# A change to a kernel

A Trainium2 kernel in raw Bass. Each change is traced through the code before it is run; then its result is given, and at the end why.

## The inputs

From the reference program:

~~~python
kernel_name = 'mk_conv_preact_d2_conv_nchw128_r4_5c31e9'
~~~

The reference program's inputs, by name, type and shape:

~~~text
x: float32 [4, 32, 64, 64]
L0_conv_conv_a_w: float32 [16, 32, 3, 3]
L0_conv_conv_a_b: float32 [16]
L0_conv_conv_b_w: float32 [16, 32, 3, 3]
L0_conv_conv_b_b: float32 [16]
L0_conv_bn_a_gamma: float32 [16]
L0_conv_bn_a_beta: float32 [16]
L0_conv_bn_a_mean: float32 [16]
L0_conv_bn_a_var: float32 [16]
L0_conv_bn_b_gamma: float32 [16]
L0_conv_bn_b_beta: float32 [16]
L0_conv_bn_b_mean: float32 [16]
L0_conv_bn_b_var: float32 [16]
L0_conv_att_a_w: float32 [1, 18, 1, 1]
L0_conv_att_a_b: float32 [1]
L0_conv_att_b_w: float32 [1, 18, 1, 1]
L0_conv_att_b_b: float32 [1]
L0_conv_att_bn_a_gamma: float32 [1]
L0_conv_att_bn_a_beta: float32 [1]
L0_conv_att_bn_a_mean: float32 [1]
L0_conv_att_bn_a_var: float32 [1]
L0_conv_att_bn_b_gamma: float32 [1]
L0_conv_att_bn_b_beta: float32 [1]
L0_conv_att_bn_b_mean: float32 [1]
L0_conv_att_bn_b_var: float32 [1]
L0_conv_attn_a_w: float32 [1, 4, 3, 3]
L0_conv_attn_b_w: float32 [1, 4, 3, 3]
L0_conv_scale1: float32 []
L0_conv_scale2: float32 []
L1_conv_offset_w: float32 [18, 32, 3, 3]
L1_conv_offset_b: float32 [18]
L1_conv_mod_w: float32 [9, 32, 3, 3]
L1_conv_mod_b: float32 [9]
L1_conv_weight: float32 [32, 32, 3, 3]
L1_conv_bias: float32 [32]
L1_conv_gamma: float32 [32]
L1_conv_beta: float32 [32]
~~~

## The kernel

This version passes the check below. Parts that the changes do not touch are left out, as marked.

~~~python
import concourse.bass as bass
from concourse import mybir
from contextlib import ExitStack
import itertools
import numpy as np
B, C, H, W = 4, 32, 64, 64
NPIX = H * W
KK = 9
BR = C // 2
P128 = B * C
PAD_T = 2
XR, XC = H + 6, W + 2
AR = H + 2
CH_ROWS = 8
NCH = H // CH_ROWS
HH = H // 2
NQ = HH // CH_ROWS
NT = B * HH
NOFF = 27
NCOL = B * NOFF
ATT_ROWS = KK * B * 2
POS_ROWS = KK * 4
MAP_ROWS = ATT_ROWS + POS_ROWS
IMLEN = H * AR
NATT = B * 2
NPOS = 4
GRP_ROWS = 3 * C
NPART = 3
NXP = NPART * B
SELK = NXP * 2 + 2
KW = KK * C
G3 = 3 * C
GW = KK * G3
ZPIECE = 10
ZLEAD = 6
ZSLOTS = HH + ZLEAD
KEPT = 14
X_ENDS = (0, 2, 4, 6, 7, 8)
BR_EPS, ATT_EPS, GN_EPS, BN_EPS = 1e-3, 1e-5, 1e-5, 1e-5
BANK = 512
CREDIT = 4
V_CB, V_GAMMA, V_BETA, V_MEAN, V_VAR, V_ATTW, V_SCALE, V_DBIAS, V_DGAMMA, V_DBETA = range(10)
A_WGH, A_WGW, A_B, A_GAMMA, A_BETA, A_MEAN, A_VAR = range(7)
def conv_deform_kernel(nc, d, scratch, out):
    f32 = mybir.dt.float32
    bf16 = mybir.dt.bfloat16
    ALU = mybir.AluOpType
    ACT = mybir.ActivationFunctionType
    AX = mybir.AxisListType
    ds = bass.ds
    ctx = ExitStack()
    with ctx:
        def sb(name, shape, dt=f32):
            return ctx.enter_context(nc.sbuf_tensor(name, shape, dt))
        def sem(name):
            return ctx.enter_context(nc.semaphore(name))
        x_sb = sb("x_sb", [P128, NPIX])
        xpad = sb("xpad", [P128, XR, XC])
        vec = sb("vec", [P128, 10])
# ... lines 60 to 75 left out
        hy = sb("hy", [P128, HH * B * KK, 3])
        wzp = sb("wzp", [P128, 2, KW], bf16)
        hx = sb("hx", [P128, 4, KK, W])
        dist = hx[:, :, :, :].rearrange("p a k x -> p a (k x)")
# ... lines 80 to 89 left out
        far_s = sb("far_s", [P128, C])
        zreg = sb("zreg", [P128, ZSLOTS, KW])
        preg = sb("preg", [P128, KK * HH * W], bf16)
        areg = sb("areg", [P128, 2 * B * CH_ROWS * XC])
        wreg = sb("wreg", [P128, NPIX // 2])
        sreg = sb("sreg", [P128, ZSLOTS * P128 // 2])
        w0 = wreg[0:3 * C, 0:3 * C].rearrange("p (x o) -> p x o", x=3)
        def xrep_of(flat):
            return flat[0:3 * C, :].rearrange("p (b n) -> p b n", b=B)
        REP = B * CH_ROWS * XC
        free_p = preg[:, 2 * NPIX:2 * NPIX + 4 * REP].bitcast(f32)
        xrep_homes = (hx[:, :, :, :].rearrange("p a k x -> p (a k x)")[:, 0:REP],
                      zreg[:, :, :].rearrange("p a n -> p (a n)")[:, 0:REP], areg[:, 0:REP])
        xrep = [xrep_of(v) for v in (
            hx[:, :, :, :].rearrange("p a k x -> p (a k x)")[:, 0:REP],
            prod[:, :, :].rearrange("p a n -> p (a n)")[:, 0:REP],
            offs[:, :, :].rearrange("p y n -> p (y n)")[:, 0:REP],
            hy[:, :, :].rearrange("p n r -> p (n r)")[:, 0:REP],
            areg[:, 0:REP], areg[:, REP:2 * REP],
            free_p[:, 0:REP], free_p[:, REP:2 * REP])]
        xrep2 = [xrep_of(v) for v in (xrep_homes[i] for i in (0, 1, 2, 0, 1, 2, 1, 2))]
        REUSES = (None, None, None, 0, 1, 2, 4, 5)
        blkm = wreg[0:GRP_ROWS, KK * P128:(KK + 2) * P128].rearrange("p (s m) -> p s m", s=2)
        mapw = wreg[0:GRP_ROWS, (KK + 2) * P128:(KK + 5) * P128].rearrange("p (x m) -> p x m", x=3)
        tpart = wreg[:, :].bitcast(bf16)
        far_x = wreg[:, 0:6 * P128].rearrange("p (i k m) -> p i k m", i=2, k=3)
        far_z = wreg[:, 6 * P128:6 * P128 + 2 * KW].rearrange("p (i k o) -> p k i o", i=2, k=KK)
        far_p = wreg[:, 6 * P128 + 2 * KW:6 * P128 + 4 * KW].rearrange("p (k i o) -> p k i o", k=KK, i=2)
        offc = sreg[:, 0:2 * BANK].rearrange("p (u n) -> p u n", u=2)
        woff = sreg[0:GRP_ROWS, 2 * BANK:2 * BANK + 3 * C].rearrange("p (x o) -> p x o", x=3)
        xs_sb = sreg[:, 0:ZSLOTS * P128 // 2].bitcast(bf16)
        z_sb = zreg
        zflat = zreg[:, :, :].rearrange("p a n -> p (a n)")
        attrep = zflat[0:GRP_ROWS, 0:AR * AR].rearrange("p (r x) -> p r x", x=AR)
        wz_rep = zflat[:, 2 * AR * AR:2 * AR * AR + KW]
        wz_rest = zflat[:, 2 * AR * AR + KW:2 * AR * AR + 2 * KW]
        wz_parts = zflat[:, 2 * AR * AR + 2 * KW:2 * AR * AR + 3 * KW + KW // 2].bitcast(bf16)\
            .rearrange("p (q n) -> p q n", q=3)
        xparts = zflat[:, ZSLOTS * KW - NPART * ZSLOTS * W:ZSLOTS * KW].bitcast(bf16)\
            .rearrange("p (q n) -> p q n", q=NPART)
        xrest = prod[:, :, :].rearrange("p a n -> p (a n)")[:, HH * B * KK:HH * B * KK + ZPIECE * P128]
        far_tab = zflat[:, NPIX:NPIX + B * KW + 2 * B * P128]
        wz_far = far_tab[:, 0:B * KW].rearrange("p (b n) -> p b n", b=B)
        sel_far = far_tab[0:SELK, B * KW:].bitcast(bf16).rearrange("p (e n) -> p e n", n=P128)
        out_t = zflat[:, 0:NPIX]
        f_sb = preg[:, 0:2 * NPIX].bitcast(f32)
        px = preg[0:SELK, :].rearrange("p (k n) -> p k n", k=KK)
        acc = areg[:, 0:NPIX].rearrange("p (y b o) -> p y b o", y=HH, b=B)
        parts = areg[:, REP:REP + HH * NPART * B * KK // 2].bitcast(bf16)\
            .rearrange("p (y k q b) -> p y k q b", y=HH, k=KK, q=NPART)
        sig = dist[:, 0:2, 0:BANK]
        bstats = dist[:, 0, 0:NCH * 6].rearrange("p (c s) -> p c s", s=6)
        hyt = prod[:, :, :].rearrange("p a n -> p (a n)")[:, 0:HH * B * KK]
        ps = ctx.enter_context(nc.psum_tensor("ps", [P128, 8 * BANK], f32))
        x_loaded = [sem(f"x_loaded{i}") for i in range(len(X_ENDS) - 1)]
        xrep_ready = [sem(f"xrep_ready{c}") for c in range(NCH)]
        xrep_last = [sem(f"xrep_last{c}") for c in range(NCH)]
        zeroed = sem("zeroed")
        w0_loaded = sem("w0_loaded")
        params_loaded = sem("params_loaded")
        map_loaded = sem("map_loaded")
        late_loaded = sem("late_loaded")
        vchain = sem("vchain")
        st_ready = sem("st_ready")
        pool_turns = sem("pool_turns")
        load_turns = sem("load_turns")
        pe_turns = sem("pe_turns")
        warmed = sem("warmed")
        warm_in = sem("warm_in")
        root_in = sem("root_in")
        root_done = sem("root_done")
        x1_ready = sem("x1_ready")
# ... lines 162 to 179 left out
        hx_ready = sem("hx_ready")
        rep2_ready = [sem(f"rep2_ready{c}") for c in range(NCH)]
        rep2_last = [sem(f"rep2_last{c}") for c in range(NCH)]
        cv_ready = sem("cv_ready")
        cv_saved = sem("cv_saved")
        split_low = sem("split_low")
        xparts_low = sem("xparts_low")
        folded = sem("folded")
        far_zeroed = sem("far_zeroed")
        far_loaded = sem("far_loaded")
        off_ready = sem("off_ready")
        off_saved = sem("off_saved")
        parts_ready = sem("parts_ready")
        tp_ready = sem("tp_ready")
        tp_saved = sem("tp_saved")
        px_ready = sem("px_ready")
        mod_ready = sem("mod_ready")
        hya_ready = sem("hya_ready")
        hy_ready = sem("hy_ready")
        quarter_link = sem("quarter_link")
        split = sem("split")
        wz_loaded = sem("wz_loaded")
        wzp_ready = sem("wzp_ready")
        xparts_ready = sem("xparts_ready")
        xparts_stored = sem("xparts_stored")
        xs_loaded = sem("xs_loaded")
        zrow_made = sem("zrow_made")
        zrow_saved = sem("zrow_saved")
        lead_made = sem("lead_made")
        lead_saved = sem("lead_saved")
        dist_made = sem("dist_made")
        dist_ready = sem("dist_ready")
        g_ready = sem("g_ready")
        g_used = sem("g_used")
        acc_ready = sem("acc_ready")
        acc_final = sem("acc_final")
        outt_made = sem("outt_made")
        outt_saved = sem("outt_saved")
        bst_ready = sem("bst_ready")
        bmean_ready = sem("bmean_ready")
        bvar_in = sem("bvar_in")
        bvar_ready = sem("bvar_ready")
        bnc_ready = sem("bnc_ready")
        relu_ready = sem("relu_ready")
        res_ready = sem("res_ready")
        stored = sem("stored")
        reach_in = sem("reach_in")
        reach_t = sem("reach_t")
        reach_col = sem("reach_col")
        reach_row = sem("reach_row")
        reach_read = sem("reach_read")
        reach_ready = sem("reach_ready")
        far_staged = sem("far_staged")
        far_zmade = sem("far_zmade")
        far_zsaved = sem("far_zsaved")
        far_made = sem("far_made")
        far_used = sem("far_used")
        far_turns = sem("far_turns")
        offv = offs[:, :, :].rearrange("p y (b j k) -> p y b j k", b=B, j=3)
        oy_v, ox_v, mod_v = (offv[:, :, :, j, :] for j in range(3))
        def per_tile(ap):
            return ap.rearrange("p (y b k) -> p y b k", y=HH, b=B)
        HALF = W // 2
        ZH = KW // 2
        def dist_ps(bank):
            return ps[:, bank * BANK:(bank + 2) * BANK].rearrange("p (h n) -> p h n", h=2)[:, :, 0:KK * HALF]
        def zt_ps(bank):
            return ps[:, bank * BANK:(bank + 2) * BANK].rearrange("p (h n) -> p h n", h=2)\
                [:, :, KK * HALF:KK * HALF + ZH]
        PAIR_BANKS = (0, 2)
        TAPS = (range(0, BANK // G3), range(BANK // G3, KK))
        def g_ps(u, h):
            at = (4 + 2 * u + h) * BANK
            return ps[:, at:at + len(TAPS[h]) * G3].rearrange("p (k r o) -> p k r o", r=3, o=C)
        tp_ps = ps[0:NPART * B * KK, 4 * BANK:5 * BANK].bitcast(bf16)
        far_ps = [ps[:, (2 + h) * BANK:(2 + h) * BANK + len(TAPS[h]) * 2 * C]
                  .rearrange("p (k i o) -> p k i o", i=2, o=C) for h in range(2)]
        def z_ps(u, bank=6):
            return ps[:, (bank + u) * BANK:(bank + u) * BANK + KW]
        LEAD_BANKS = (0, 0, 2, 2, 0, 0)
        def pair(row):
            return xpad[:, ds(row, 2, step=HH), :]
        def col(i, n=P128):
            return small[0:n, i:i + 1]
        MV, RSTD, BS, BB, MV2, RSTD2, MVB, SQ, MEANB, DB, SC, SH, T0, T1 = \
            0, 2, 3, 4, 5, 7, 8, 10, 11, 12, 14, 15, 16, 17
        ROOT_IN, ROOT_OUT, ROOT_TMP = 40, 44, 48
        PX_DMAS = KK
        NLATE = 3 + B + 4
        NREP = C * 3
        REPLEN = CH_ROWS * XC
        LOADS = [(q * CH_ROWS + (ZLEAD if q else 0), (q + 1) * CH_ROWS + ZLEAD) for q in range(NQ)]
        PIECES = [(q * ZPIECE, min((q + 1) * ZPIECE, ZSLOTS)) for q in range(NQ)]
        NORM1 = NCH // 2 + 1
        block = ctx.enter_context(nc.Block())
        SYNC_ROWS, ACT_ROWS, POOL_ROWS = range(0, 4), range(4, 8), range(8, 12)
        SYNC_ROWS2, ACT_ROWS2, POOL_ROWS2 = range(0, 5), range(5, 7), range(7, 12)
        def replicate(eng, c, rows, homes, done):
            for n in rows:
                b, dy = n // 3, n % 3
                r = c * CH_ROWS + PAD_T - 1 + dy
                eng.dma_start(homes[c][dy * C:(dy + 1) * C, b, :],
                              xpad[b * C:(b + 1) * C, r:r + CH_ROWS, :].rearrange("c r x -> c (r x)"))\
                    .then_inc(done[c], 16)
        def replicate2(eng, c, rows, done=rep2_ready):
            eng.wait_ge(norm2, c + 1)
            if REUSES[c] is not None:
                eng.wait_ge(cv_ready, REUSES[c] + 1)
            replicate(eng, c, rows, xrep2, done)
        FAR = H + 2
        FAR1 = 128
        def far_rows(eng, tile, turn):
            tiles, turns, code = (eng.alloc_register(n) for n in ("far_tiles", "far_turn", "far_code"))
            eng.reg_mov(tiles, 0)
            eng.reg_mov(turns, 0)
            eng.reg_load(code, next_far[0:1, 0:1])
            with eng.While(lambda: eng.snap(code, min_val=0, max_val=NT * FAR1) < NT * FAR1):
                now = eng.snap(code, min_val=0, max_val=NT * FAR1 - 1)
                t = eng.snap(now // FAR1, min_val=0, max_val=NT - 1)
                reach_t = eng.snap(now % FAR1, min_val=1, max_val=FAR)
                y, b = eng.snap(t // B, min_val=0, max_val=HH - 1), eng.snap(t % B, min_val=0, max_val=B - 1)
                tile(b, y, eng.snap(tiles, min_val=0, max_val=NT))
                eng.reg_add(tiles, tiles, 1)
                with eng.Fori(1, reach_t + 1) as e:
                    turn(b, y, e + 1, eng.snap(turns, min_val=0, max_val=NT * FAR))
                    eng.reg_add(turns, turns, 1)
                eng.reg_load(code, next_far[0:1, ds(t + 1, 1)])
        @block.sync
        def _(sync):
            for i, (c0, c1) in enumerate(zip(X_ENDS[:-1], X_ENDS[1:])):
                sync.dma_start(x_sb[:, c0 * BANK:c1 * BANK], d["x"][:, c0 * BANK:c1 * BANK])\
                    .then_inc(x_loaded[i], 16)
            for dy in range(3):
                sync.dma_start(w0[dy * C:(dy + 1) * C, :, :], d["w0"][:, 3 * dy:3 * dy + 3, :])\
                    .then_inc(w0_loaded, 16)
            for i in range(4):
                sync.dma_start(wz_rep[i * C:(i + 1) * C, :], d["wz"]).then_inc(wz_loaded, 16)
            sync.wait_ge(tables_zeroed, 4)
            for dy in range(3):
                for at, n, t0 in ((0, NATT, 0), (NATT, NPOS, ATT_ROWS)):
                    rows = slice(dy * C + at, dy * C + at + n)
                    sync.dma_start(rowm[rows, :], d["rowm"][t0:t0 + n, :]).then_inc(map_loaded, 16)
# ... lines 322 to 338 left out
            def store_parts(q):
                sync.wait_ge(xparts_ready, q + 1)
                sync.wait_ge(xparts_low, q + 1)
                for b in range(B):
                    sync.dma_start(scratch.rearrange("(b q c) f -> b c q f", b=B, q=NPART)
                                   [b, :, :, PIECES[q][0] * P128:PIECES[q][1] * P128],
                                   xparts[b * C:(b + 1) * C, :, PIECES[q][0] * P128:PIECES[q][1] * P128])\
                        .then_inc(xparts_stored, 16)
            def load_piece(b, q):
                f0, f1 = LOADS[q][0] * P128, LOADS[q][1] * P128
                rows = scratch.rearrange("(b r) f -> b r f", b=B)[ds(b, 1), :, f0:f1]\
                    .rearrange("b r f -> (b r) f")
                sync.dma_start(xs_sb[0:NPART * C, f0:f1], rows).then_inc(xs_loaded, 16)
                sync.dma_start(xs_sb[NPART * C:P128, f0:f1], rows[0:C, :]).then_inc(xs_loaded, 16)
            def regroup_offsets(q0, q1, counted, taps=range(KK)):
                n = 2 * CH_ROWS * W
                g, at = q0 // 2, q0 % 2 * n
                sync.wait_ge(px_ready, 16 * (1 + counted))
                sync.wait_ge(tp_saved, q1 + CREDIT)
                for k in taps:
                    sync.dma_start(px[g * NXP:(g + 1) * NXP, k, at:at + (q1 - q0) * n],
                                   tpart[k * NXP:(k + 1) * NXP, q0 * n:q1 * n]).then_inc(px_ready, 16)
            def rows_for(*chunks):
                for c in chunks:
                    replicate2(sync, c, SYNC_ROWS2)
            rows_for(0, 1, 2, 3)
            store_parts(0)
            rows_for(4, 5)
            store_parts(1)
            rows_for(6, 7)
            regroup_offsets(0, 2, 0)
            store_parts(2)
            sync.wait_ge(off_ready, NCH)
            sync.wait_ge(xparts_stored, 16 * B * (NQ - 1))
            load_piece(0, 0)
            regroup_offsets(2, 3, PX_DMAS)
            store_parts(NQ - 1)
            regroup_offsets(3, 4, 2 * PX_DMAS)
            for q in range(1, NQ):
                sync.wait_ge(xs_loaded, 32 * q)
                if q == NQ - 1:
                    sync.wait_ge(xparts_stored, 16 * B * NQ)
                load_piece(0, q)
            with sync.Fori(1, B) as b:
                for q in range(NQ):
                    sync.wait_ge(zrow_made, b * HH + ((q + 1) * CH_ROWS - HH + 2))
                    sync.sem_inc(load_turns, 1)
                    sync.wait_ge(xs_loaded, b * (32 * NQ) + 32 * q)
                    sync.sem_inc(load_turns, 1)
                    load_piece(b, q)
            sync.wait_ge(far_zeroed, 2)
            for b in range(B):
                sync.dma_start(wz_far[b * C:(b + 1) * C, b, :], d["wz"]).then_inc(far_loaded, 16)
            for h in range(2):
                sync.dma_start(sel_far.rearrange("p (e h) n -> p e h n", h=2)[:, :, h, h * W:(h + 1) * W],
                               d["sel"].bitcast(bf16)[:, 0:B, :].rearrange("p b (g x) -> p (b g) x", g=2))\
                    .then_inc(far_loaded, 16)
            for c in range(NCH):
                sync.wait_ge(res_ready, c + 1)
                sync.dma_start(out[:, c * BANK:(c + 1) * BANK], x_sb[:, c * BANK:(c + 1) * BANK])\
                    .then_inc(stored, 16)
            sync.wait_ge(stored, 16 * NCH)
        @block.gpsimd
        def _(pool):
            pool.memset(xpad[:, :, :], 0.0).then_inc(xpad_zeroed, 1)
            pool.memset(attrep, 0.0).then_inc(attpad_zeroed, 1)
            pool.memset(woff[:, :, :], 0.0).then_inc(zeroed, 1)
            pool.memset(offbc[:, :], 0.0).then_inc(zeroed, 1)
            pool.wait_ge(attpad_zeroed, 1)
            for dy in range(3):
                at = dy * C + NATT
                pool.dma_start(attrep[at:at + NPOS, 1:1 + H, :].rearrange("p r x -> p (r x)"),
                               d["pos"][3 * dy * NPOS:(3 * dy + 1) * NPOS, :]).then_inc(pos_loaded, 16)
            for c in range(NCH):
                pool.wait_ge(norm1, (c + 1) // 2 + 1)
                replicate(pool, c, POOL_ROWS, xrep, xrep_last)
            def split_low_rows(q):
                n = PIECES[q][1] - PIECES[q][0]
                at = PIECES[q][0]
                src = xpad[:, at + HH:at + HH + n, 1:1 + W]
                rest = xrest[:, 0:n * P128].rearrange("p (n g x) -> p g n x", g=2, x=W)[:, 1]
# ... lines 420 to 435 left out
            replicate2(pool, 4, POOL_ROWS2, rep2_last)
            split_low_rows(1)
            replicate2(pool, 5, POOL_ROWS2, rep2_last)
            replicate2(pool, 6, POOL_ROWS2, rep2_last)
            split_low_rows(2)
            replicate2(pool, 7, POOL_ROWS2, rep2_last)
            split_low_rows(3)
            far_row = pool.alloc_register("far_row")
            def far_stage(b, y, row, n):
                pool.wait_ge(far_zmade, n + CREDIT)
                pool.sem_inc(pool_turns, 1)
                for i in range(2):
                    for ky in range(3):
                        for g in range(2):
                            at = y * 2 + (g + ky - 1 + PAD_T) + (row * -1 if i else row)
                            pool.reg_alu(far_row, at + FAR, FAR + PAD_T - 1, ALU.max)
                            pool.reg_alu(far_row, far_row, FAR + PAD_T + H, ALU.min)
                            pool.reg_alu(far_row, far_row, FAR, ALU.subtract)
                            r = pool.snap(far_row, min_val=PAD_T - 1, max_val=PAD_T + H)
                            copy = pool.tensor_copy(far_x[:, i, ky, g * W:(g + 1) * W],
                                                    xpad[:, ds(r, 1), 1:1 + W]
                                                    .rearrange("p a x -> p (a x)"))
                copy.then_inc(far_staged, 1)
            for i in range(NT // 2):
                pool.wait_ge(g_used, 2 * i + 2 + CREDIT)
                for g in range(2):
                    slots = prod[:, i % 2 * 2 + g, :].rearrange("p (a n) -> p a n", a=C // 2)
                    moved = 3 * KK - KEPT
                    pool.tensor_tensor(slots[:, :, 0:2 * moved], slots[:, :, 0:2 * moved], slots[:, :, 2 * KEPT:6 * KK],
                                       ALU.add).then_inc(folded, 1)
            pool.wait_ge(acc_ready, NT)
            pool.memset(far_tab[:, 0:B * KW], 0.0).then_inc(far_zeroed, 1)
            pool.memset(far_tab[:, B * KW:], 0.0).then_inc(far_zeroed, 1)
            pool.wait_ge(reach_ready, 2)
            pool.wait_ge(px_ready, 16 * (1 + 3 * PX_DMAS))
            far_rows(pool, lambda b, y, n: None, far_stage)
        @block.tensor
        def _(pe):
            pe.wait_ge(w0_loaded, 16 * 3)
            def conv_chunk(c, u):
                pe.wait_ge(xrep_ready[c], 16 * (len(SYNC_ROWS) + len(ACT_ROWS)))
                pe.wait_ge(xrep_last[c], 16 * len(POOL_ROWS))
                rows = xrep[c].rearrange("p b (r x) -> p b r x", x=XC)
                for dx in range(3):
                    for b in range(B):
                        mm = pe.matmul(ps[b * C:(b + 1) * C, u * BANK:(u + 1) * BANK], w0[:, dx, :],
                                       rows[:, b, :, dx:dx + W], start=dx == 0, stop=dx == 2,
                                       tile_position=(0, b * C))
                mm.then_inc(conv_ready, 1)
            def att_chunk(c, u):
                pe.wait_ge(f_ready, c + (1 + CREDIT))
                pe.wait_ge(att_saved, 2 * c + (CREDIT - 2))
                if c >= 2:
                    pe.wait_ge(att_shifted, c - 1)
                pe.matmul(ps[0:GRP_ROWS, (2 + u) * BANK:(3 + u) * BANK], attw[:, :],
                          f_sb[:, ds(c * BANK, BANK)], start=True, stop=True).then_inc(att_ready, 1)
            def map_chunk(c, u):
                last = min(c + 2, NCH)
                pe.wait_ge(att_saved, 2 * last + CREDIT)
                pe.wait_ge(att_shifted, last)
                pe.wait_ge(sig_ready, c + (CREDIT - 1))
                for dx in range(3):
                    mm = pe.matmul(ps[:, (4 + u) * BANK:(5 + u) * BANK], mapw[:, dx, :],
                                   attrep[:, c * CH_ROWS + 1:(c + 1) * CH_ROWS + 1, dx:dx + W],
                                   start=dx == 0, stop=dx == 2)
                mm.then_inc(map_ready, 1)
# ... lines 502 to 515 left out
            def keep_clock(n):
                for _ in range(n):
                    pe.matmul(ps[:, 7 * BANK:8 * BANK], mapw[:, 0, :],
                              wreg[0:GRP_ROWS, KK * P128:KK * P128 + BANK], start=True, stop=True)
            pe.wait_ge(late_loaded, 16 * NLATE)
            def distance(b, y, bank=0):
                w = sel[:, ds(b, 1), :].rearrange("p a n -> p (a n)")
                for h in range(2):
                    mm = pe.matmul(dist_ps(bank)[:, h, :], w, px[:, :, ds(y * W + h * HALF, HALF)],
                                   start=True, stop=True)
                mm.then_inc(dist_made, 1)
            def conv2_chunk(c):
                pe.wait_ge(rep2_ready[c], 16 * (len(SYNC_ROWS2) + len(ACT_ROWS2)))
                pe.wait_ge(rep2_last[c], 16 * len(POOL_ROWS2))
                if c >= 2:
                    pe.wait_ge(cv_saved, c - 1)
                rows = xrep2[c].rearrange("p b (r x) -> p b r x", x=XC)
                for dx in range(3):
                    for b in range(B):
                        mm = pe.matmul(ps[b * C:(b + 1) * C, c % 2 * BANK:(c % 2 + 1) * BANK], woff[:, dx, :],
                                       rows[:, b, :, dx:dx + W], start=dx == 0, stop=dx == 2,
                                       tile_position=(0, b * C))
                mm.then_inc(cv_ready, 1)
            def turn_chunk(c):
                pe.wait_ge(cv_saved, c + 1)
                if c >= 2:
                    pe.wait_ge(off_saved, c - 1)
                for i in range(4):
                    mm = pe.transpose(ps[:, (2 + c % 2) * BANK + i * P128:(2 + c % 2) * BANK + (i + 1) * P128],
                                      offc[:, c % 2, i * P128:(i + 1) * P128], identf[:, :])
                mm.then_inc(off_ready, 1)
            def parts_quarter(q):
                pe.wait_ge(parts_ready, q + 1)
                pe.wait_ge(tp_saved, q + CREDIT)
                for i in range(CH_ROWS):
                    mm = pe.transpose(tp_ps[:, i * P128:(i + 1) * P128],
                                      parts[:, ds(q * CH_ROWS + i, 1), :, :, :]
                                      .rearrange("p y k q b -> p (y k q b)"), identh[:, :])
                mm.then_inc(tp_ready, 1)
# ... lines 555 to 563 left out
            turn_chunk(NCH - 1)
            parts_quarter(NQ - 2)
            def keep_clock_short(n):
                for _ in range(n):
                    pe.matmul(ps[:, 5 * BANK:6 * BANK], identh[0:SELK, :], tpart[0:SELK, 0:BANK],
                              start=True, stop=True)
            keep_clock_short(2)
            pe.wait_ge(reach_in, NQ)
            pe.transpose(ps[:, 6 * BANK:6 * BANK + P128], reach[:, :], identf[:, :]).then_inc(reach_t, 1)
            keep_clock_short(5)
            parts_quarter(NQ - 1)
            pe.wait_ge(reach_col, 1)
            pe.matmul(ps[0:1, 7 * BANK:7 * BANK + P128], reach_c[:, 1:2], identf[:, :],
# ... lines 577 to 579 left out
            distance(0, 0, PAIR_BANKS[0])
            pe.wait_ge(reach_read, 1)
            distance(0, 1, PAIR_BANKS[1])
            def z_row(n, u, bank=6):
                for i in range(2):
                    mm = pe.matmul(z_ps(u, bank), xs_sb[:, ds(n * P128, P128)], wzp[:, i, :],
                                   start=i == 0, stop=i == 1)
                return mm
            pe.wait_ge(wzp_ready, 4)
            keep_clock_short(3)
            def sample(out, w, z):
                def tap(g, k):
                    s = slice(g * W, (g + 1) * W)
                    return pe.matmul(out(k)[s], w[s, k, :], z(k)[s], start=True, stop=True,
                                     tile_position=(g * W, g * W))
                low, high = TAPS
                for a, b in zip(low, high):
                    tap(0, a)
                    tap(1, b)
                tap(0, low[-1])
                for a, b in zip(high, low):
                    tap(0, a)
                    tap(1, b)
                return tap(1, low[-1])
            for b in range(B):
                pe.wait_ge(xs_loaded, b * (32 * NQ) + 32)
                pe.wait_ge(zrow_saved, b * HH + CREDIT)
                pe.wait_ge(dist_ready, b * HH + 3)
                for j in range(ZLEAD):
                    if j >= 4:
                        pe.wait_ge(lead_saved, b * ZLEAD + (j - 3))
                    z_row(j, j % 2, LEAD_BANKS[j]).then_inc(lead_made, 1)
                for y in range(0, HH, 2):
                    t = b * HH + y
                    if y % CH_ROWS == 0:
                        q = y // CH_ROWS
                        pe.wait_ge(xs_loaded, (b * NQ + q + 1) * 32)
                        if t == CH_ROWS:
                            pe.wait_ge(px_ready, 16 * (1 + 3 * PX_DMAS))
                    pe.wait_ge(dist_ready, t + 3)
                    pe.wait_ge(zrow_saved, t + CREDIT)
                    if y == 0:
                        pe.wait_ge(lead_saved, (b + 1) * ZLEAD)
                    for u in range(2):
                        distance((t + 2 + u) // HH, (t + 2 + u) % HH, PAIR_BANKS[u])
                    for u in range(2):
                        for h in range(2):
                            for i in range(2):
                                mm = pe.matmul(zt_ps(PAIR_BANKS[u])[:, h, :],
                                               xs_sb[:, (y + u + ZLEAD) * P128:(y + u + ZLEAD + 1) * P128],
                                               wzp[:, i, h * ZH:(h + 1) * ZH], start=i == 0, stop=i == 1)
                        mm.then_inc(zrow_made, 1)
                    pe.wait_ge(hx_ready, t + 3)
                    def tap(u, g, k):
                        s, h = slice(g * W, (g + 1) * W), k // len(TAPS[0])
                        return pe.matmul(g_ps(g, h)[u * W:(u + 1) * W, k - TAPS[h][0], :, :], hx[s, (t + u) % 4, k, :],
                                         z_sb[s, y + u + k // 3:y + u + k // 3 + 3, k * C:(k + 1) * C],
                                         start=True, stop=True, tile_position=(g * W, u * W))
                    for turn in range(2):
                        pe.wait_ge(g_used, t + turn + 3)
                        high, low = TAPS[1 - turn], TAPS[turn]
                        for a, c in itertools.zip_longest(low, high):
                            if a is not None:
                                tap(0, 0, a)
                            if c is not None:
                                tap(1, 1, c)
                            if a is not None:
                                mm = tap(1, 0, a)
                            if c is not None:
                                mm = tap(0, 1, c)
                        mm.then_inc(g_ready, 1)
            def far_tile(b, y, n):
                pe.wait_ge(dist_ready, n + (NT + 3))
                pe.wait_ge(far_loaded, 16 * (B + 2))
                half = pe.snap(y // (HH // 2), min_val=0, max_val=1)
                first = pe.snap((y % (HH // 2)) * 2, min_val=0, max_val=HH - 2)
                for i in range(2):
                    for h in range(2):
                        w = sel_far[:, ds(b * 4 + half * 2 + h, 1), :].rearrange("p a n -> p (a n)")
                        mm = pe.matmul(dist_ps(0)[:, i, :], w, px[:, :, ds(first * W + (h * W + i * HALF), HALF)],
                                       start=h == 0, stop=h == 1)
                mm.then_inc(dist_made, 1)
            def far_turn(b, y, row, n):
                pe.wait_ge(far_staged, n + 1)
                for i in range(2):
                    for ky in range(3):
                        s = slice(ky * 3 * C, (ky + 1) * 3 * C)
                        mm = pe.matmul(z_ps(i)[:, s], far_x[:, i, ky, :],
                                       wz_far[:, ds(b, 1), s], start=True, stop=True)
                mm.then_inc(far_zmade, 1)
# ... lines 670 to 672 left out
                def out(k):
                    h = k // len(TAPS[0])
                    return far_ps[h][:, k - TAPS[h][0], :, :]
                sample(out, hx[:, 0], lambda k: far_z[:, k, :, :]).then_inc(far_made, 1)
            pe.wait_ge(acc_ready, NT)
            pe.wait_ge(zrow_saved, NT + CREDIT)
            pe.wait_ge(px_ready, 16 * (1 + 3 * PX_DMAS))
# ... lines 680 to 696 left out
        def _(act):
# ... lines 698 to 711 left out
            def root(i, n=P128, w=1):
                act.wait_ge(root_in, i + 1)
                act.activation(small[0:n, ROOT_OUT:ROOT_OUT + w], small[0:n, ROOT_IN:ROOT_IN + w],
                               ACT.Sqrt).then_inc(root_done, 1)
# ... lines 716 to 723 left out
            def save_branches(c, u):
                act.wait_ge(conv_ready, c + 1)
                act.activation(f_sb[:, ds(c * BANK, BANK)], ps[:, u * BANK:(u + 1) * BANK],
                               ACT.Identity, bias=col(BB), scale=col(BS)).then_inc(f_ready, 1)
            def sigmoid_map(c, u):
                act.wait_ge(map_ready, c + 1)
                act.wait_ge(sig_used, c + (CREDIT - 1))
                act.activation(sig[:, u, :], ps[:, (4 + u) * BANK:(5 + u) * BANK], ACT.Sigmoid)\
                    .then_inc(sig_ready, 1)
            def shift_att(c, u):
                act.wait_ge(att_ready, c + 1)
                act.activation(attrep[2 * C:2 * C + NATT, c * CH_ROWS:(c + 1) * CH_ROWS, 1:1 + W],
                               ps[2 * C:2 * C + NATT, (2 + u) * BANK:(3 + u) * BANK]
                               .rearrange("p (r x) -> p r x", x=W), ACT.Copy).then_inc(att_shifted, 1)
# ... lines 738 to 754 left out
            def distance(t, bank=0):
                act.activation(hx[:, t % 4, :, :].rearrange("p k (h x) -> p h k x", h=2),
                               dist_ps(bank).rearrange("p h (k x) -> p h k x", k=KK), ACT.Abs)\
                    .then_inc(dist_ready, 1)
            def weights(t):
                act.activation(dist[:, t % 4, :], dist[:, t % 4, :],
                               ACT.Relu, bias=rbias[:, 0:1], scale=-1.0).then_inc(hx_ready, 1)
            def offsets(q):
                rows = ds(q * CH_ROWS, CH_ROWS)
                act.wait_ge(off_saved, 2 * q + 2)
                act.activation(mod_v[:, rows], mod_v[:, rows], ACT.Sigmoid).then_inc(mod_ready, 1)
                for r in range(3):
                    act.activation(per_tile(hy[:, :, r])[:, rows], oy_v[:, rows], ACT.Abs,
                                   bias=rbias[:, r:r + 1]).then_inc(hya_ready, 1)
            def save_parts(q):
                rows = ds(q * CH_ROWS, CH_ROWS)
                act.wait_ge(tp_ready, q + 1)
                act.activation(tpart[0:NPART * B * KK, q * CH_ROWS * P128:(q + 1) * CH_ROWS * P128], tp_ps,
                               ACT.Copy).then_inc(tp_saved, 1)
            def save_conv2(c):
                act.wait_ge(cv_ready, c + 1)
                if c >= 2:
                    act.wait_ge(off_ready, c - 1)
                act.activation(offc[:, c % 2, :], ps[:, c % 2 * BANK:(c % 2 + 1) * BANK],
                               ACT.Identity, bias=offbc[:, :]).then_inc(cv_saved, 1)
            def save_offsets(c):
                act.wait_ge(off_ready, c + 1)
                act.activation(offs[:, 4 * c:4 * c + 4, :].rearrange("p t (b n) -> p t b n", b=B),
                               ps[:, (2 + c % 2) * BANK:(3 + c % 2) * BANK]
                               .rearrange("p (t b r) -> p t b r", t=4, b=B)[:, :, :, 0:NOFF],
                               ACT.Copy).then_inc(off_saved, 1)
            for c in range(3):
                replicate2(act, c, ACT_ROWS2)
            act.wait_ge(late_loaded, 16 * NLATE)
            for c in range(NCH):
                if 3 <= c + 2 < NCH:
                    replicate2(act, c + 2, ACT_ROWS2)
                save_conv2(c)
                if c >= 1:
                    save_offsets(c - 1)
                if c >= 2 and c % 2 == 0:
                    offsets(c // 2 - 1)
                if c in (5, 7):
                    save_parts((c - 5) // 2)
            save_offsets(NCH - 1)
            offsets(NQ - 1)
            save_parts(NQ - 2)
            save_parts(NQ - 1)
            for u in range(2):
                act.wait_ge(dist_made, u + 1)
                distance(u, PAIR_BANKS[u])
            for u in range(2):
                act.wait_ge(dist_ready, u + 2)
                weights(u)
            for b in range(B):
                act.wait_ge(xparts_stored, 16 * B * (NQ - 1))
                for j in range(ZLEAD):
                    act.wait_ge(lead_made, b * ZLEAD + (j + 1))
                    act.activation(z_sb[:, j, :], z_ps(j % 2, LEAD_BANKS[j]), ACT.Copy).then_inc(lead_saved, 1)
                for y in range(0, HH, 2):
                    t = b * HH + y
                    if t == CH_ROWS:
                        act.wait_ge(xparts_stored, 16 * B * NQ)
                    both = ps[:, :].rearrange("p (a h n) -> p a h n", h=2, n=BANK)[:, 0:2, :, :]
                    slot = (t + 2) % 4
                    if t >= 2:
                        act.wait_ge(g_ready, t + 3)
                    act.wait_ge(dist_made, t + 4)
                    act.wait_ge(zrow_made, t + 4)
                    for u in range(2):
                        distance(t + u + 2, PAIR_BANKS[u])
                    act.activation(z_sb[:, y + ZLEAD:y + ZLEAD + 2, :].rearrange("p u (h n) -> p u h n", h=2),
                                   both[:, :, :, KK * HALF:KK * HALF + ZH], ACT.Copy).then_inc(zrow_saved, 2)
                    act.wait_ge(dist_ready, t + 5)
                    act.activation(dist[:, slot:slot + 2, :], dist[:, slot:slot + 2, :],
                                   ACT.Relu, bias=rbias[:, 0:1], scale=-1.0).then_inc(hx_ready, 2)
            def far_tile(b, y, n):
                act.wait_ge(dist_made, n + (NT + 3))
                act.wait_ge(hx_ready, n + (NT + 3))
                distance(0)
                act.wait_ge(dist_ready, n + (NT + 4))
                weights(0)
            def far_turn(b, y, row, n):
                act.wait_ge(far_zmade, n + (1 + CREDIT))
                for i in range(2):
                    save = act.activation(far_z[:, :, i, :],
                                          z_ps(i).rearrange("p (k o) -> p k o", k=KK), ACT.Copy)
                save.then_inc(far_zsaved, 1)
            act.wait_ge(reach_ready, 2)
            far_rows(act, far_tile, far_turn)
            act.activation(warm[:, 5:6], warm[:, 0:1], ACT.Sqrt).then_inc(warmed, 1)
            for c in range(NCH):
                act.wait_ge(outt_made, c + 1)
                act.activation(out_t[:, c * BANK:(c + 1) * BANK], ps[:, (c % 4) * BANK:(c % 4 + 1) * BANK],
                               ACT.Identity, bias=vec[:, V_DBIAS:V_DBIAS + 1]).then_inc(outt_saved, 1)
            root(4)
            act.wait_ge(bnc_ready, 1)
            for c in range(NCH):
                act.activation(out_t[:, c * BANK:(c + 1) * BANK], out_t[:, c * BANK:(c + 1) * BANK],
                               ACT.Relu, bias=col(SH), scale=col(SC)).then_inc(relu_ready, 1)
        @block.vector
        def _(vector):
            links = 0
            roots = 0
            def chain(ins):
                nonlocal links
                links += 1
                ins.then_inc(vchain, 1)
                vector.wait_ge(vchain, links)
            def rstd(dst, var, eps):
                nonlocal roots
                n, w = dst.shape
                v, r, t = (small[0:n, i:i + w] for i in (ROOT_IN, ROOT_OUT, ROOT_TMP))
                vector.tensor_scalar(v, var, eps, None, ALU.add).then_inc(root_in, 1)
                roots += 1
                vector.wait_ge(root_done, roots)
                chain(vector.reciprocal(dst, r))
                chain(vector.tensor_tensor(t, dst, dst, ALU.mult))
                chain(vector.scalar_tensor_tensor(t, t, -0.5, v, ALU.mult, ALU.mult))
                chain(vector.scalar_tensor_tensor(dst, t, 1.5, dst, ALU.add, ALU.mult))
            vector.memset(rowm[:, :], 0.0).then_inc(tables_zeroed, 1)
            vector.memset(attt[:, :, :, :], 0.0).then_inc(tables_zeroed, 1)
            vector.memset(attm[:, :], 0.0).then_inc(tables_zeroed, 1)
            vector.memset(blkm[:, :, :], 0.0).then_inc(tables_zeroed, 1)
# ... lines 879 to 910 left out
            R = GRP_ROWS
# ... lines 912 to 914 left out
            M_ATT, M_GH, M_GW, M_PR, M_ONE = (rowm[:, i:i + 1] for i in range(5))
# ... lines 916 to 948 left out
            def save_att(c, u):
                vector.wait_ge(att_ready, c + 1)
                for dy in range(2):
                    r = c * CH_ROWS + 2 - dy
                    vector.tensor_copy(attrep[dy * C:dy * C + NATT, r:r + CH_ROWS, 1:1 + W],
                                       ps[dy * C:dy * C + NATT, (2 + u) * BANK:(3 + u) * BANK]
                                       .rearrange("p (r x) -> p r x", x=W)).then_inc(att_saved, 1)
# ... lines 956 to 967 left out
            def statistics(c):
                vector.wait_ge(x1_ready, c + 1)
                vector.bn_stats(stats[:, c, :], x_sb[:, c * BANK:(c + 1) * BANK]).then_inc(st_ready, 1)
# ... lines 971 to 986 left out
            def link(ins, q, n):
                ins.then_inc(quarter_link, 1)
                vector.wait_ge(quarter_link, q * links_q + (n + 1))
# ... lines 990 to 1020 left out
            def vertical_weights(q):
                rows = ds(q * CH_ROWS, CH_ROWS)
                vector.wait_ge(mod_ready, q + 1)
                for r in range(3):
                    hyr = per_tile(hy[:, :, r])[:, rows]
                    vector.wait_ge(hya_ready, q * 3 + (r + 1))
                    link(vector.tensor_scalar(hyr, hyr, -1.0, 0.0, ALU.add, ALU.min), q, 3 + r)
                    vector.scalar_tensor_tensor(hyr, hyr, -2.0, mod_v[:, rows], ALU.mult, ALU.mult)\
                        .then_inc(hy_ready, 1)
            vector.wait_ge(norm2, NCH)
            with vector.Fori(0, NQ - 1) as q:
                offsets(q)
                vertical_weights(q)
            offsets(NQ - 1)
            vector.wait_ge(reach_t, 1)
            chain(vector.tensor_reduce(reach_c[:, 0:1], ps[:, 6 * BANK:6 * BANK + P128], AX.X, ALU.max))
# ... lines 1037 to 1040 left out
            vector.tensor_copy(reach_i[:, :], ps[0:1, 7 * BANK:7 * BANK + P128]).then_inc(reach_read, 1)
            vertical_weights(NQ - 1)
            vector.wait_ge(reach_read, 1)
            chain(vector.tensor_copy(far_code[:, 1, 0:NT], reach_i[:, :]))
# ... lines 1045 to 1049 left out
                                       None, ALU.add))
            chain(vector.memset(far_code[:, 1, NT:2 * NT], float(FAR1 * NT)))
            for i in range(7):
                a_, b_ = far_code[:, i % 2, :], far_code[:, 1 - i % 2, :]
                chain(vector.tensor_tensor(b_[:, 0:NT], a_[:, 0:NT], a_[:, 1 << i:NT + (1 << i)], ALU.min))
            vector.tensor_copy(next_far[:, :], far_code[:, 1, 0:NT + 1]).then_inc(reach_ready, 2)
            vector.wait_ge(hy_ready, NQ * 3)
            vector.wait_ge(xparts_low, NQ)
            def weigh(i, turn):
                b, y = i // (HH // 2), i % (HH // 2)
                vector.wait_ge(g_ready, 2 * i + turn + 1 + 3)
                for g in range(2):
                    if turn == 0 and i >= 2:
                        vector.wait_ge(acc_ready, 2 * (i - 2) + g + 1)
                    h = g ^ turn
                    at = ((y + g * (HH // 2)) * B + b) * KK
                    wv = hy[:, at:at + KK, :].rearrange("p k r -> p (k r)").unsqueeze(2).unsqueeze(3)\
                        .to_broadcast([P128, 3 * KK, C // 2, 2])
                    pv = prod[:, i % 2 * 2 + g, :].rearrange("p (a n e) -> p n a e", a=C // 2, e=2)
                    n0, n1 = 3 * TAPS[h][0], 3 * (TAPS[h][-1] + 1)
                    gv = g_ps(g, h).rearrange("p k r (a e) -> p (k r) a e", e=2)
                    mul = vector.tensor_tensor(pv[:, n0:n1], gv, wv[:, n0:n1], ALU.mult)
                mul.then_inc(g_used, 1)
            def add_up(i, g):
                b, y = i // (HH // 2), i % (HH // 2)
                vector.wait_ge(folded, 2 * i + g + 1)
                here = acc[:, y + g * (HH // 2), b, :].rearrange("p (a e) -> p a e", e=2)
                vector.tensor_reduce(here, prod[:, i % 2 * 2 + g, :]
                                     .rearrange("p (a n e) -> p a e n", a=C // 2, e=2)[:, :, :, 0:KEPT],
                                     AX.X, ALU.add).then_inc(acc_ready, 1)
            for i in range(NT // 2):
                weigh(i, 0)
                weigh(i, 1)
                if i > 0:
                    add_up(i - 1, 0)
                    add_up(i - 1, 1)
            for g in range(2):
                add_up(NT // 2 - 1, g)
            def far_tile(b, y, n):
                vector.memset(far_r[:, :], 1.0).then_inc(far_turns, 1)
            def far_turn(b, y, row, n):
                oy = offs[:, ds(y, 1), ds(b * NOFF, KK)].rearrange("p a k -> p (a k)")
                mod = offs[:, ds(y, 1), ds(b * NOFF + 2 * KK, KK)].rearrange("p a k -> p (a k)")
                vector.drain()
                vector.tensor_scalar(far_r[:, :], far_r[:, :], 1.0, None, ALU.add)
                vector.drain()
                for i in range(2):
                    vector.tensor_scalar(far_w[:, :, i], oy, far_r[:, :], 2.0,
                                         ALU.add if i else ALU.subtract, ALU.mult)
                vector.drain()
                vector.tensor_scalar(far_u[:, :, :], far_w[:, :, :], -1.0, -2.0, ALU.mult, ALU.add)
                vector.drain()
                vector.scalar_tensor_tensor(far_w[:, :, :], far_w[:, :, :], -2.0, far_u[:, :, :],
                                            ALU.add, ALU.max)
                vector.drain()
                vector.scalar_tensor_tensor(far_w[:, :, :], far_w[:, :, :], 0.0,
                                            mod.unsqueeze(2).to_broadcast([P128, KK, 2]),
                                            ALU.min, ALU.mult)
                vector.drain()
                vector.wait_ge(far_made, n + 1)
                for h in range(2):
                    k0, k1 = TAPS[h][0], TAPS[h][-1] + 1
                    mul = vector.tensor_tensor(far_p[:, k0:k1], far_ps[h],
                                               far_w[:, k0:k1, :].unsqueeze(3)
# ... lines 1114 to 1122 left out
            vector.wait_ge(reach_ready, 2)
            vector.wait_ge(acc_ready, NT)
            far_rows(vector, far_tile, far_turn)
            vector.drain().then_inc(acc_final, 1)
# ... lines 1127 to 1147 left out
def _lay_out(i):
# ... lines 1149 to 1152 left out
    def bf(v):
        return (np.ascontiguousarray(v, f).view(np.uint32) >> 16).astype(np.uint16)
    d = {"x": a["x"].reshape(P128, NPIX)}
    taps = lambda w: np.ascontiguousarray(w.reshape(w.shape[0], w.shape[1], KK))
    both = lambda n: np.concatenate([L0(n.replace("?", "a")), L0(n.replace("?", "b"))])
# ... lines 1158 to 1163 left out
    d["vec"] = np.tile(np.stack(cols, 1), (B, 1))
    ow, ob = L1("offset_w"), L1("offset_b")
    d["woff"] = taps(np.concatenate([ow[0::2], ow[1::2], L1("mod_w")])).transpose(1, 2, 0)
    d["offb"] = np.tile(np.concatenate([ob[0::2], ob[1::2], L1("mod_b")]), (P128, B))
    d["wz"] = taps(L1("weight")).transpose(1, 2, 0).reshape(C, KW)
    per = [[L0(f"att_{s}_w")[0, BR, 0, 0], L0(f"att_{s}_w")[0, BR + 1, 0, 0], L0(f"att_{s}_b")[0],
            L0(f"att_bn_{s}_gamma")[0], L0(f"att_bn_{s}_beta")[0], L0(f"att_bn_{s}_mean")[0],
            L0(f"att_bn_{s}_var")[0]] for s in "ab"]
    d["attp"] = np.tile(np.array(per, f).T[None], (MAP_ROWS, 1, 1))
    tap = np.concatenate([np.repeat(np.arange(KK), B * 2), np.repeat(np.arange(KK), 4)])
    chan = np.concatenate([np.zeros(ATT_ROWS, int), np.tile([1, 2, 3, 0], KK)])
    attn = np.stack([taps(L0("attn_a_w"))[0], taps(L0("attn_b_w"))[0]])
    d["attt"] = np.stack([attn[:, 0, tap], attn[:, chan, tap]]).transpose(2, 0, 1)
    kind = np.concatenate([np.zeros(ATT_ROWS, int), np.tile([1, 2, 3, 4], KK)])
# ... lines 1178 to 1180 left out
    rb = np.concatenate([np.tile(np.repeat(np.arange(B), 2), KK), np.full(POS_ROWS, -1)])
    rbr = np.concatenate([np.tile([0, 1], KK * B), np.full(POS_ROWS, -1)])
# ... lines 1183 to 1214 left out
def kernel(**inputs):
# ... lines 1216 to 1220 left out
    for name, v in data.items():
        arrays[f"in_{name}"] = v
        aps[name] = nc.dram_tensor(f"in_{name}", v.shape, mybir.dt.from_np(v.dtype),
                                   kind="ExternalInput").ap()
    out = nc.dram_tensor("out", (P128, NPIX), mybir.dt.float32, kind="ExternalOutput").ap()
    scratch = nc.dram_tensor("scratch", (B * NPART * C, ZSLOTS * P128), mybir.dt.bfloat16).ap()
# ... lines 1227 to 1230 left out
~~~

## The check

Each version is built for the chip and then run in the instruction-level simulator with its race detector on. The run must end, and the outputs must be finite and agree with the reference within bounds. A version can fail by a data race, a semaphore race, a deadlock, NaN or inf, wrong values, a read of memory that it has not written, or a refusal by the build. The simulator fills memory that was never written with NaN and refuses most reads of bytes that still belong to an earlier tile.

## Change 1, to the kernel above

~~~diff
--- before.py
+++ after.py
@@ -128,7 +128,7 @@
         xparts = zflat[:, ZSLOTS * KW - NPART * ZSLOTS * W:ZSLOTS * KW].bitcast(bf16)\
             .rearrange("p (q n) -> p q n", q=NPART)
         xrest = prod[:, :, :].rearrange("p a n -> p (a n)")[:, HH * B * KK:HH * B * KK + ZPIECE * P128]
-        far_tab = zflat[:, NPIX:NPIX + B * KW + 2 * B * P128]
+        far_tab = zflat[:, 0:B * KW + 2 * B * P128]
         wz_far = far_tab[:, 0:B * KW].rearrange("p (b n) -> p b n", b=B)
         sel_far = far_tab[0:SELK, B * KW:].bitcast(bf16).rearrange("p (e n) -> p e n", n=P128)
         out_t = zflat[:, 0:NPIX]
@@ -256,6 +256,7 @@
                   .rearrange("p (k i o) -> p k i o", i=2, o=C) for h in range(2)]
         def z_ps(u, bank=6):
             return ps[:, (bank + u) * BANK:(bank + u) * BANK + KW]
+        DVE_LEADS = 4
         LEAD_BANKS = (0, 0, 2, 2, 0, 0)
         def pair(row):
             return xpad[:, ds(row, 2, step=HH), :]
@@ -288,6 +289,7 @@
             replicate(eng, c, rows, xrep2, done)
         FAR = H + 2
         FAR1 = 128
+        FAR_PIECES = 4
         def far_rows(eng, tile, turn):
             tiles, turns, code = (eng.alloc_register(n) for n in ("far_tiles", "far_turn", "far_code"))
             eng.reg_mov(tiles, 0)
@@ -386,7 +388,7 @@
                     sync.wait_ge(xs_loaded, b * (32 * NQ) + 32 * q)
                     sync.sem_inc(load_turns, 1)
                     load_piece(b, q)
-            sync.wait_ge(far_zeroed, 2)
+            sync.wait_ge(far_zeroed, FAR_PIECES)
             for b in range(B):
                 sync.dma_start(wz_far[b * C:(b + 1) * C, b, :], d["wz"]).then_inc(far_loaded, 16)
             for h in range(2):
@@ -463,9 +465,10 @@
                     moved = 3 * KK - KEPT
                     pool.tensor_tensor(slots[:, :, 0:2 * moved], slots[:, :, 0:2 * moved], slots[:, :, 2 * KEPT:6 * KK],
                                        ALU.add).then_inc(folded, 1)
-            pool.wait_ge(acc_ready, NT)
-            pool.memset(far_tab[:, 0:B * KW], 0.0).then_inc(far_zeroed, 1)
-            pool.memset(far_tab[:, B * KW:], 0.0).then_inc(far_zeroed, 1)
+                piece = i - (NT // 2 - HH // 2 + 6)
+                if 0 <= piece < FAR_PIECES:
+                    n = (B * KW + 2 * B * P128) // FAR_PIECES
+                    pool.memset(far_tab[:, piece * n:(piece + 1) * n], 0.0).then_inc(far_zeroed, 1)
             pool.wait_ge(reach_ready, 2)
             pool.wait_ge(px_ready, 16 * (1 + 3 * PX_DMAS))
             far_rows(pool, lambda b, y, n: None, far_stage)
@@ -808,7 +811,7 @@
                 weights(u)
             for b in range(B):
                 act.wait_ge(xparts_stored, 16 * B * (NQ - 1))
-                for j in range(ZLEAD):
+                for j in range(DVE_LEADS, ZLEAD):
                     act.wait_ge(lead_made, b * ZLEAD + (j + 1))
                     act.activation(z_sb[:, j, :], z_ps(j % 2, LEAD_BANKS[j]), ACT.Copy).then_inc(lead_saved, 1)
                 for y in range(0, HH, 2):
@@ -845,6 +848,8 @@
             act.activation(warm[:, 5:6], warm[:, 0:1], ACT.Sqrt).then_inc(warmed, 1)
             for c in range(NCH):
                 act.wait_ge(outt_made, c + 1)
+                if c == 0:
+                    act.wait_ge(far_loaded, 16 * (B + 2))
                 act.activation(out_t[:, c * BANK:(c + 1) * BANK], ps[:, (c % 4) * BANK:(c % 4 + 1) * BANK],
                                ACT.Identity, bias=vec[:, V_DBIAS:V_DBIAS + 1]).then_inc(outt_saved, 1)
             root(4)
@@ -1077,9 +1082,18 @@
                 vector.tensor_reduce(here, prod[:, i % 2 * 2 + g, :]
                                      .rearrange("p (a n e) -> p a e n", a=C // 2, e=2)[:, :, :, 0:KEPT],
                                      AX.X, ALU.add).then_inc(acc_ready, 1)
+            def lead_rows(b):
+                if b == 0:
+                    vector.wait_ge(xparts_stored, 16 * B * NQ)
+                for j in range(DVE_LEADS):
+                    vector.wait_ge(lead_made, b * ZLEAD + (j + 1))
+                    vector.tensor_copy(z_sb[:, j, :], z_ps(j % 2, LEAD_BANKS[j])).then_inc(lead_saved, 1)
+            lead_rows(0)
             for i in range(NT // 2):
                 weigh(i, 0)
                 weigh(i, 1)
+                if (i + 1) % (HH // 2) == 0 and i + 1 < NT // 2:
+                    lead_rows((i + 1) // (HH // 2))
                 if i > 0:
                     add_up(i - 1, 0)
                     add_up(i - 1, 1)
~~~

### Trace

1. Hunks in order.
 - `far_tab` moves from `zflat[:, NPIX:...]` to `zflat[:, 0:B*KW + 2*B*P128]`, that is columns 0..2176. `wz_far` and `sel_far` move with it.
 - `DVE_LEADS = 4` and `FAR_PIECES = 4` are new constants.
 - Sync waits `far_zeroed` for 4 instead of 2.
 - Pool drops `wait_ge(acc_ready, NT)` and its two memsets, and gains four memsets inside the fold loop.
 - ACT copies only leads j = 4, 5. Before its first `out_t` write it waits `far_loaded` for 16*(B+2).
 - DVE gains `lead_rows(b)`, which copies leads j = 0..3 from PSUM banks 0..3 to `z_sb` and increments `lead_saved`.

2. Sizes. KW = 288 and B = 4, so B*KW = 1152 and 2*B*P128 = 1024, a total of 2176. Four pieces of 544 cover it exactly. One z slot is 288 columns: piece 0 lies in slots 0..1, piece 1 in 1..3, piece 2 in 3..5, piece 3 in 5..7. The slices are fp32 SBUF, legal for Pool memsets.

3. Does Pool clear z rows that PE still reads? NT//2 = 64 and HH//2 = 16, so `piece = i - 54`, with pieces at i = 54..57. At i = 54 Pool has waited `g_used >= 2*54 + 2 + 4`, so both turns of `weigh(54)` are complete. DVE passed `g_ready` there, so PE finished t = 108, b = 3, y = 12. The lowest later row is 14, from `z_sb[s, y + u + k // 3:...]` at i = 55. Slots 0..7 are dead in the last batch. Their ACT and DVE writes precede those matmuls through `lead_saved` and `zrow_saved`. Closed by `pool.wait_ge(g_used, 2 * i + 2 + CREDIT)`.

4. Do the far DMAs and readers follow the zeroing? Only Pool increments `far_zeroed`, four times, and `sync.wait_ge(far_zeroed, FAR_PIECES)` is the full count. Six DMAs then give 96 on `far_loaded`. PE `far_tile` waits 16*(B+2) = 96. Closed.

5. The new `far_tab` lies inside `out_t = zflat[:, 0:NPIX]`. ACT could overwrite it while DMAs land, if no far tile exists. `act.wait_ge(far_loaded, 16 * (B + 2))` at c == 0 orders that. Where far tiles exist, the PE reads come before the output transposes if those follow the far loop; the Trainium skill (TensorE) states that matmuls start and complete in program order. The lines that increment `outt_made` are left out, so nothing is guessed beyond that.

6. What did the removed `acc_ready` wait protect on Pool? After it, `far_stage` writes `far_x` in `wreg` columns 0..768. Those bytes were `tpart`, read by the px DMAs (`pool.wait_ge(px_ready, 16 * (1 + 3 * PX_DMAS))` remains) and by `keep_clock_short` before the main loop, which the last `g_used` wait covers. `xpad` is only read. Printed accesses are closed; PE lines 680 to 696 are unseen.

7. `lead_rows(0)` targets slots 0..3, columns 0..1152, once `attrep`. PE read `attrep` in `map_chunk` before its lead matmuls, so `lead_made` orders that. `xparts` begins at 10944 - 7296 = column 3648, outside these slots. The full `xparts_stored` wait depends on sync stores that do not need the sampling loop. No cycle appears there.

8. `lead_rows(1)` is called at i = 15 after both weigh turns and before `add_up(14, *)`. PE needs `zrow_saved`, `dist_ready` and `xs_loaded` from ACT and sync to make batch 1's leads, none of which needs `add_up(14)`. The batch-0 readers of slots 0..3 ended before `g_ready` for i = 15. No lead call follows i = 63. Deadlock and slot reuse close.

9. PSUM banks of leads 0..5: `z_ps(j % 2, LEAD_BANKS[j])` gives 0, 1, 2, 3, 0, 1. Bank 1 is written for j = 1, read by DVE, then rewritten for j = 5. `tensor_copy` from fp32 PSUM to fp32 SBUF is legal on DVE.

10. The guards are `if j >= 4: pe.wait_ge(lead_saved, b * ZLEAD + (j - 3))`. For b = 0, j = 4 waits for 1 and j = 5 waits for 2. Before the change ACT alone incremented `lead_saved`, in order j = 0, 1, 2, ..., so value 2 meant lead 1 had been read. Now DVE increments for j = 0..3 and ACT for j = 4, 5. Can value 2 arise otherwise?

11. Run it. PE writes leads 0..3 without a wait. DVE copies lead 0: `lead_saved` = 1. PE writes lead 4 to bank 0 and raises `lead_made` to 5. ACT's only wait for j = 4 is `act.wait_ge(lead_made, b * ZLEAD + (j + 1))`, now met, so ACT copies lead 4 and increments `lead_saved`. Nothing makes ACT wait for DVE's copy of lead 1. If DVE is delayed there, `lead_saved` = 2 from DVE 0 plus ACT 4, and PE writes lead 5 into bank 1 while DVE has not read lead 1.

12. Could timing hide it? With the Trainium skill's VectorE and ScalarE cycle table, a DVE copy of 288 columns from PSUM takes about 425 ns, while the alternative needs a PE lead and then an ACT copy of about 380 ns after DVE 0. DVE 1 therefore normally comes first, and the values are likely right. Timing is not order: ACT's increment for j = 4 is unordered with PE's wait for 2. The same holds for b = 1, 2, 3 at 6b + 2.

13. The other waits on this semaphore: for j = 4, value 6b + 1 can come only from DVE's lead 0, since ACT 4 depends on it; the y == 0 wait takes the total 6(b + 1). Those close. `lead_made` has PE as its only incrementer.

14. Ranking. Values and liveness should hold in the simulated timing, and the `far_tab` move is ordered. The fault is the `lead_saved` wait for j = 5, which either DVE's lead 1 or ACT's lead 4 can satisfy; the possible bank 1 overwrite is its consequence. The forecast is that the race detector reports a semaphore race on `lead_saved` in the first batch.

Verdict before the run: it fails with a semaphore race (chance of passing: 12 in 100).

### Result

The version failed with a semaphore race.

~~~text
SemaphoreRace: Activation (I-5287) increments semaphore 197:lead_saved from 4 to 5 and is not ordered after PE (I-1390)'s wait for it >= 2, which can be met by DVE (I-6352) (incremented it to 2) and also by this update: on hardware the wait may pass after either.
~~~

## Trying a fix

Steps 10, 11 and 14 found this. In batch 0, Activation's `lead_saved` update from 4 to 5 is its lead 4 copy; PE's wait for 2 guards lead 5's bank and means DVE's lead 1. ACT must follow DVE's four increments, in every batch.

~~~diff
--- before.py
+++ after.py
@@ -812,4 +812,5 @@
             for b in range(B):
                 act.wait_ge(xparts_stored, 16 * B * (NQ - 1))
+                act.wait_ge(lead_saved, b * ZLEAD + DVE_LEADS)
                 for j in range(DVE_LEADS, ZLEAD):
                     act.wait_ge(lead_made, b * ZLEAD + (j + 1))
~~~

ACT's two increments per batch now follow DVE's four, so 6b + 1 and 6b + 2 can mean only DVE's leads 0 and 1, and bank 1 is read before lead 5. The new risk is a cycle, but PE makes leads 0 to 3 without a `lead_saved` wait, and DVE's copies need no lead 4 or 5. No semaphore is added. A second fault in left-out lines, hidden by the first message, remains possible. Chance of passing: 88 in 100.

The patched version passed the check.

The pass confirms that ordering ACT's copies behind DVE's clears the report and ends without deadlock in the simulator; it was not run on a chip. The wait adds more order than needed: 6b + 2 would be enough by the code, though not tested, and 6b + 4 also gives up the overlap of ACT's lead 4 with DVE's leads 2 and 3. A semaphore of its own for DVE, at the j >= 4 and y == 0 waits, is the other place to mend.

## Why change 1 failed

The rule that decides the case is about waits for at least a count: an increment that the wait did not count, if it is large enough to stand in for one that it did (here all are 1), is safe only when ordered after the wait or after the increments that it counted. Before the change ACT alone incremented, in the order j = 0 to 5, so each count named one copy.

A chip could be harmed (not run): PE may overwrite bank 1 before DVE's read, which then returns lead 5's values, or during it, a collision that the Trainium skill's PSUM page says raises an error and spoils reads.

The trace in hindsight. Steps 10 and 11 decided it and hold. Recounted: four pieces of 544 make 2176; `g_used` 2*54 + 2 + 4 = 114; `xparts` starts at 10944 - 7296 = 3648; copies take about 425 and 383 ns by the cycle table. Step 12's guess that DVE normally finishes first fits the message, where ACT's increment is the fifth. Step 6 left PE lines unseen and step 5 the `outt_made` lines; the patched version leaves the `far_tab` move, the piecewise memsets and the new `far_loaded` wait alone, so its pass settles those for the simulator only, and only on the paths that the run took.

To carry over. When part of a loop's work moves to a second engine that keeps the same semaphore, check each intermediate wait value for another mix of increments that reaches it; here 2 could be DVE's leads 0 and 1, or DVE's lead 0 and ACT's lead 4.
